# A change to a kernel

A Trainium2 kernel in raw Bass. Each change is traced through the code before it is run; then its result is given, and at the end why.

## The inputs

From the reference program:

~~~python
kernel_name = 'mk_sandwich_d1_jaxref_r4_7a4c79'
_drawn_inputs = setup_inputs
def setup_inputs(seed: int=0):
    np.random.seed(seed)
    _w = jnp.asarray
    def _L0_attn_setup():
        import jax, jax.numpy as jnp
        import numpy as np
        B, N, D = (8, 256, 256)
        H = 16
        HD = D // H
        key = jax.random.key(seed)
        ks = jax.random.split(key, 5)
        s = 0.02
        return {'x': jax.random.normal(ks[0], (B, N, D), dtype=jnp.float32), 'w_attn': jax.random.normal(ks[1], (D, 3 * D), dtype=jnp.float32) * s, 'b_attn': jnp.zeros((3 * D,), dtype=jnp.float32), 'w_proj': jax.random.normal(ks[2], (D, D), dtype=jnp.float32) * s, 'b_proj': jnp.zeros((D,), dtype=jnp.float32)}
    _L0_attn_in = _L0_attn_setup()
    def _L0_ffn_setup():
        import jax, jax.numpy as jnp
        import numpy as np
        D_IN, D_HID = (256, 1024)
        def _ternary(key, shape):
            return jax.random.randint(key, shape, -1, 2).astype(jnp.float32)
        def _tlin(x, w, s):
            return jnp.einsum('bsi,oi->bso', x, w) * s
        key = jax.random.key(seed)
        ks = jax.random.split(key, 12)
        inv = lambda fan: 1.0 / np.sqrt(fan).astype(np.float32)
        return {'x': jax.random.normal(ks[0], (4, 512, D_IN), dtype=jnp.float32), 'w1_w': _ternary(ks[1], (D_HID, D_IN)), 'w1_s': jax.random.uniform(ks[2], (D_HID,), dtype=jnp.float32) * inv(D_IN), 'w2_w': _ternary(ks[3], (D_HID, D_IN)), 'w2_s': jax.random.uniform(ks[4], (D_HID,), dtype=jnp.float32) * inv(D_IN), 'h1_w': _ternary(ks[5], (D_HID, D_HID)), 'h1_s': jax.random.uniform(ks[6], (D_HID,), dtype=jnp.float32) * inv(D_HID), 'h2_w': _ternary(ks[7], (D_HID, D_HID)), 'h2_s': jax.random.uniform(ks[8], (D_HID,), dtype=jnp.float32) * inv(D_HID), 'w3_w': _ternary(ks[9], (D_IN, D_HID)), 'w3_s': jax.random.uniform(ks[10], (D_IN,), dtype=jnp.float32) * inv(D_HID)}
    _L0_ffn_in = _L0_ffn_setup()
    _d = {'L0_attn_x': _L0_attn_in['x'], 'L0_attn_w_attn': _L0_attn_in['w_attn'], 'L0_attn_b_attn': _L0_attn_in['b_attn'], 'L0_attn_w_proj': _L0_attn_in['w_proj'], 'L0_attn_b_proj': _L0_attn_in['b_proj'], 'L0_ffn_w1_w': _L0_ffn_in['w1_w'], 'L0_ffn_w1_s': _L0_ffn_in['w1_s'], 'L0_ffn_w2_w': _L0_ffn_in['w2_w'], 'L0_ffn_w2_s': _L0_ffn_in['w2_s'], 'L0_ffn_h1_w': _L0_ffn_in['h1_w'], 'L0_ffn_h1_s': _L0_ffn_in['h1_s'], 'L0_ffn_h2_w': _L0_ffn_in['h2_w'], 'L0_ffn_h2_s': _L0_ffn_in['h2_s'], 'L0_ffn_w3_w': _L0_ffn_in['w3_w'], 'L0_ffn_w3_s': _L0_ffn_in['w3_s']}
    _x0 = _d['L0_attn_x']
    _d['L0_attn_x'] = jax.random.normal(jax.random.fold_in(jax.random.key(seed), 1), (1, 4096, 256), dtype=_x0.dtype)
    del _x0
    return _d
def setup_inputs(seed=0):
    import zlib
    import numpy as np
    out = dict(_drawn_inputs(seed))
    spreads = {'L0_attn_b_attn': (0.0, 0.1), 'L0_attn_b_proj': (0.0, 0.1)}
    factors = {}
    for name, (base, spread) in spreads.items():
        noise = np.random.default_rng([zlib.crc32(name.encode()), seed]).standard_normal(out[name].shape)
        drawn = base * np.exp(spread * noise) if base else spread * noise
        out[name] = jnp.asarray(drawn.astype(out[name].dtype))
    for name, factor in factors.items():
        out[name] = (out[name] * factor).astype(out[name].dtype)
    return out
~~~

## The kernel

This version passes the check below. Parts that the changes do not touch are left out, as marked.

~~~python
from contextlib import ExitStack
import concourse.bass as bass
from concourse import mybir
F32 = mybir.dt.float32
BF = mybir.dt.bfloat16
FR = mybir.dt.float32r
I32 = mybir.dt.int32
ALU = mybir.AluOpType
ACT = mybir.ActivationFunctionType
AX = mybir.AxisListType
T = 4096
D = 256
H = 16
HD = 16
F = 1024
CW = 512
NC = T // CW
GH = 4
NG = H // GH
SLOTS = 4
PBN = 8
STB = [0, 1, 2]
MXB = [3, 4, 5]
OUB = [6, 7]
MARGIN = 3
NEG = -1.0e30
EPS = 1e-5
KPART = [0, 0, 1, 0, 2, 1]
QPART = [0, 1, 0, 2, 0, 1]
ROWS = 96
# ... lines 31 to 34 left out
class Program:
# ... lines 36 to 38 left out
    def put(self, engine, make, wait=(), inc=None, general=False):
        wait = [w for w in wait if w is not None]
        step = None
        if inc is not None:
            step = 16 if engine == "sync" or isinstance(make, Dma) else 1
            inc.n += step
        self.queues[engine].append((make, wait, inc, step, general))
        return (inc, inc.n) if inc is not None else None
    def branch(self, flag, ready):
# ... lines 48 to 50 left out
        queue = self.queues[engine]
# ... lines 52 to 63 left out
    def emit(self, e, queue, reached):
        for make, wait, inc, step, _ in queue:
            for sem, value in wait:
                if reached.get(id(sem), 0) < value:
# ... lines 68 to 70 left out
            if inc is not None:
                ins.then_inc(inc.handle, step)
class Dma:
    def __init__(self, dst, src):
        self.dst, self.src = (a.bitcast(F32) if a.dtype == FR else a for a in (dst, src))
    def __call__(self, e):
        return e.dma_start(self.dst, self.src)
def build(nc, x, w_attn, b_attn, b_qk, w_proj, b_proj, w1t, w1_s, w2t, w2_s, h1t, h1_s, h2t, h2_s,
          w3t, w3_s, ident, out):
    scr = nc.dram_tensor("qk_parts", (3, 2 * D, T), BF, kind="Internal").ap()
    mscr = nc.dram_tensor("row_max", (NG * NC, 3, GH * CW), BF, kind="Internal").ap()
    oscr = nc.dram_tensor("attn_out", (D, T), F32, kind="Internal").ap()
    dscr = nc.dram_tensor("attn_den", (H, T), F32, kind="Internal").ap()
    ctx = ExitStack()
    with ctx:
        def sb(name, shape, dt=F32):
            return ctx.enter_context(nc.sbuf_tensor(name, shape, dt))
        def sem(name):
            return Count(ctx.enter_context(nc.semaphore(name)))
        base = -(-nc.sbuf_base // 32) * 32
        sb("area", [128, 18432 + 16384 + 8192 + 8704])
        def at(name, first, n, dt=F32):
            return nc.alloc_sbuf_tensor_at(name, [128, n], dt, offset=base + 4 * first)
        A0, A1, A2, A3 = 0, 18432, 18432 + 16384, 18432 + 16384 + 8192
        r4 = at("r4", A0, 18432)
        r1 = at("r1", A1, 16384)
        r2 = at("r2", A2, 8192)
        V = at("V", A3, 8704)[:, :].rearrange("p (t h d) -> p t h d", t=T // 128, h=H)
        wres = at("wres", A0, 14336, FR)
        tail = at("tail", A0 + 14336, 3072)
# ... lines 101 to 110 left out
        flag = sb("flag", [1, 1])
        idf = sb("idf", [128, 128])
        idb = sb("idb", [128, 128], BF)
        mask_q = sb("mask_q", [128, 128], BF)
        mask_k = sb("mask_k", [128, 128], BF)
        wa = r2[:, 4096:5632].rearrange("p (k n) -> p k n", k=2)
        ba = sb("ba", [128, 4])
        bv = sb("bv", [128, D])
        stats = sb("stats", [128, 4, 6])
        mv = sb("mv", [128, 4, 2])
        ve = sb("ve", [128, 4])
        rstd = sb("rstd", [128, 4])
        half = sb("half", [128, 4])
# ... lines 124 to 127 left out
        ps = ctx.enter_context(nc.psum_tensor("ps", [128, 8, 512], F32))
        KS = r1[:, :].bitcast(BF).rearrange("p (b h t) -> p b h t", b=2, h=GH)
        QS = r2[:, 0:4096].bitcast(BF).rearrange("p (s h t) -> p s h t", s=SLOTS, h=GH)
        PB = r2[:, 4096:8192].rearrange("p (n t) -> p n t", n=PBN)
        P = Program()
        put = P.put
# ... lines 134 to 136 left out
        t_id = put("sync", Dma(idf[:, :], ident), inc=s_id)
# ... lines 138 to 140 left out
        t_w = put("sync", Dma(bv[:, :], b_attn[2 * D:3 * D].rearrange("(a n) -> a n", a=1)
                              .to_broadcast([128, D])), inc=s_w)
# ... lines 143 to 148 left out
        t_c = put("vector", lambda e: e.tensor_copy(idb[:, :], idf[:, :]), [t_id], s_c)
# ... lines 150 to 158 left out
        s_st = sem("s_st")
        s_pw = sem("s_pw")
        def norm_scale(tiles, ready):
            for i, a in enumerate(tiles):
                t = put("vector", lambda e, i=i, a=a: e.bn_stats(stats[:, i, :], a), ready, s_st)
            for i in range(4):
                t1 = put("vector", lambda e, i=i: e.bn_aggr(mv[:, i, :], stats[:, i, :]), [t], s_st)
            t2 = put("vector", lambda e: e.tensor_scalar(ve[:, :], mv[:, :, 0:2].rearrange(
                "p i c -> p c i")[:, 1, :], EPS, None, ALU.add), [t1], s_st)
            return put("gpsimd", lambda e: e.tensor_tensor(rstd[:, :], ve[:, :], half[:, :],
                       ALU.pow), [t2], s_pw)
        def cut(buf):
            o = buf * 9216
            v = r4[:, o:o + 9216]
            return dict(
                X=v[:, 0:1024].rearrange("p (i d) -> p i d", i=4),
                XT=v[:, 1024:2048].rearrange("p (k t) -> p k t", k=2),
                T0=v[:, 2048:4096].rearrange("p (f t) -> p f t", f=4),
                R=v[:, 4096:6144].rearrange("p (f t) -> p f t", f=4),
                TP=[v[:, 6144 + 1024 * i:7168 + 1024 * i].bitcast(BF)
                    .rearrange("p (f t) -> p f t", f=4) for i in range(3)])
        bufs = [cut(0), cut(1)]
        s_x = [sem("s_x0"), sem("s_x1")]
        s_xn = sem("s_xn")
        s_tr = sem("s_tr")
        s_xt = sem("s_xt")
        s_qk = sem("s_qk")
        s_t0 = sem("s_t0")
        s_pt = sem("s_pt")
        s_v = sem("s_v")
        s_ve = sem("s_ve")
        s_scr = sem("s_scr")
        s_ksl = [sem(f"s_k{g}") for g in range(NG)]
        s_ql = [sem(f"s_q{s}") for s in range(SLOTS)]
        xn_done, parts_done, scr_done, xt_done, t_pv = {}, {}, {}, {}, {}
        bank_free = [t_c] * 8
        scr_sems = [sem("s_scr0"), sem("s_scr1")]
        xload = {}
        def load_x(c):
            b = bufs[c % 2]
            xload[c] = put("sync", Dma(b["X"], x[c * CW:(c + 1) * CW, :].rearrange(
                "(i p) d -> p i d", p=128)), [xn_free.get(c - 2)], s_x[c % 2])
        xn_free = {}
        def load_k(g, c, wait):
            last = None
            for i in range(6):
                last = put("sync", Dma(
                    KS[16 * i:16 * i + 16, g % 2, :, c * CW:(c + 1) * CW],
                    scr[KPART[i], D + 64 * g:D + 64 * g + 64, c * CW:(c + 1) * CW].rearrange(
                        "(h d) t -> d h t", d=HD)), wait, s_ksl[g])
            return last
        kload = {}
        load_x(0)
        load_x(1)
        for c in range(NC):
            b = bufs[c % 2]
            t_r = norm_scale([b["X"][:, i, :] for i in range(4)], [xload[c]])
            for i in range(4):
                t_xn = put("vector", lambda e, b=b, i=i: e.tensor_scalar(
                    b["X"][:, i, :], b["X"][:, i, :], mv[:, i, 0:1], rstd[:, i:i + 1],
                    ALU.subtract, ALU.mult), [t_r], s_xn)
            for k in range(2):
                for i in range(4):
                    t_tr = put("tensor", lambda e, b=b, k=k, i=i: e.transpose(
                        ps[:, k, 128 * i:128 * i + 128], b["X"][:, i, 128 * k:128 * k + 128],
                        idf[:, :]), [t_xn, bank_free[k], t_id], s_tr)
            xn_free[c] = t_tr
            for k in range(2):
                t_xt = put("scalar", lambda e, b=b, k=k: e.copy(b["XT"][:, k, :], ps[:, k, :]),
                           [t_tr, t_pv.get(c - 2)], s_xt)
                bank_free[k] = t_xt
            if c + 2 < NC:
                load_x(c + 2)
            for f in range(4):
                for k in range(2):
                    t_qk = put("tensor", lambda e, b=b, f=f, k=k: e.matmul(
                        ps[:, 2 + f % 2, :], wa[:, k, 128 * f:128 * f + 128], b["XT"][:, k, :],
                        start=(k == 0), stop=(k == 1)), [t_xt, t_w, bank_free[2 + f % 2]],
                        s_qk if k else None)
                t_t0 = put("scalar", lambda e, b=b, f=f: e.activation(
                    b["T0"][:, f, :], ps[:, 2 + f % 2, :], ACT.Identity, bias=ba[:, f:f + 1]),
                    [t_qk, parts_done.get(c - 2)], s_t0)
                bank_free[2 + f % 2] = t_t0
                put("vector", lambda e, b=b, f=f: e.tensor_copy(
                    b["TP"][0][:, f, :], b["T0"][:, f, :]), [t_t0, scr_done.get(c - 2)], s_pt)
            for i in range(4):
                for k in range(2):
                    t_v = put("tensor", lambda e, b=b, i=i, k=k: e.matmul(
                        ps[:, 4 + i % 2, 0:D], b["XT"][:, k, 128 * i:128 * i + 128],
                        wa[:, k, 2 * D:3 * D], start=(k == 0), stop=(k == 1)),
                        [bank_free[4 + i % 2]], s_v if k else None)
                bank_free[4 + i % 2] = put("vector", lambda e, c=c, i=i: e.tensor_tensor(
                    V[:, 4 * c + i, :, 0:HD], ps[:, 4 + i % 2, 0:D].rearrange(
                        "p (h d) -> p h d", h=H), bv[:, :].rearrange("p (h d) -> p h d", h=H),
                    ALU.add), [t_v, t_w], s_ve)
            t_pv[c] = t_v
            t_a = (s_pt, s_pt.n)
            for f in range(4):
                t_b = put("vector", lambda e, b=b, f=f: e.tensor_tensor(
                    b["R"][:, f, :], b["T0"][:, f, :], b["TP"][0][:, f, :], ALU.subtract),
                    [t_a], s_pt)
            for f in range(4):
                t_d = put("vector", lambda e, b=b, f=f: e.tensor_copy(
                    b["TP"][1][:, f, :], b["R"][:, f, :]), [t_b], s_pt)
            for f in range(4):
                parts_done[c] = put("vector", lambda e, b=b, f=f: e.tensor_tensor(
                    b["TP"][2][:, f, :], b["R"][:, f, :], b["TP"][1][:, f, :], ALU.subtract),
                    [t_d], s_pt)
            for i in range(3):
                scr_done[c] = put("sync", Dma(
                    scr[i].rearrange("(f p) t -> p f t", p=128)[:, :, c * CW:(c + 1) * CW],
                    b["TP"][i]), [t_a, parts_done[c]], scr_sems[c % 2])
            kload[0, c] = (0, [scr_done[c]])
        for g in range(2):
            for c in range(NC):
                t_k = load_k(g, c, [scr_done[c]])
            kload[g] = t_k
        units = []
        for g in range(NG):
            order = range(NC) if g % 2 == 0 else range(NC - 1, -1, -1)
            units += [(g, c) for c in order]
        s_ap = sem("s_ap")
        s_mx = sem("s_mx")
        s_mt = sem("s_mt")
# ... lines 283 to 287 left out
        s_pv = sem("s_pv")
        s_oc = sem("s_oc")
        s_os = [sem("s_os0"), sem("s_os1")]
        OB = tail[:, 1024:2048].rearrange("p (b t) -> p b t", b=2)
        qload, mload, st_done, os_done = {}, {}, {}, {}
        ms_done, mw_done = {}, {}
        ap_free = [bank_free[b] for b in MXB]
        st_free = [bank_free[b] for b in STB]
        pb_free = [None] * PBN
        o_free = [t_c, t_c]
        npiece = 0
        scr_all = [scr_done[NC - 2], scr_done[NC - 1]]
        def load_q(u):
            g, c = units[u]
            s = u % SLOTS
            for i in range(6):
                qload[u] = put("sync", Dma(
                    QS[16 * i:16 * i + 16, s, :, :],
                    scr[QPART[i], 64 * g:64 * g + 64, c * CW:(c + 1) * CW].rearrange(
                        "(h d) t -> d h t", d=HD)), [*scr_all, st_done.get(u - SLOTS)], s_ql[s])
        def piece(u, h, qt, k):
            nonlocal npiece
            g, c = units[u]
            b = npiece % len(MXB)
            npiece += 1
            n = CW if k < c else 128 * (qt + 1)
            bank = ps[:, MXB[b], :]
            lhs = QS[0:ROWS, u % SLOTS, h, 128 * qt:128 * qt + 128]
            rhs = KS[0:ROWS, g % 2, h, CW * k:CW * k + n]
            diag = k == c
            t = put("tensor", lambda e: e.matmul(bank[:, 0:n], lhs, rhs, start=True,
                    stop=not diag), [ap_free[b], qload[u], kload[g], *scr_all],
                    None if diag else s_ap)
            if diag:
                t = put("tensor", lambda e: e.matmul(bank[:, n - 128:n], idb[:, :], mask_q[:, :],
                        start=False, stop=True), [t_mask, t_c], s_ap)
            dst = mp[:, u % 2, 4 * h + qt, k:k + 1]
            ap_free[b] = put("vector", lambda e: e.tensor_reduce(dst, bank[:, 0:n], AX.X, ALU.max),
                             [t], s_mx)
        def row_max(u):
            nonlocal npiece
            g, c = units[u]
            b = npiece % len(MXB)
            npiece += 1
            bank = ps[:, MXB[b], :]
            t = put("vector", lambda e: e.tensor_reduce(mm[:, :], mp[:, u % 2, :, 0:c + 1], AX.X,
                    ALU.max), [(s_mx, s_mx.n), (s_mt, s_mt.n)], s_ms)
            t = put("tensor", lambda e: e.transpose(bank[0:16, 0:128], mm[:, :], idf[:, :]),
                    [t, ap_free[b]], s_mt)
            t = put("vector", lambda e: e.tensor_scalar(m1[:, 0, :], bank[0:16, 0:128], -1.0, None,
                    ALU.mult), [t, mw_done.get(u - 1)], s_ms)
            t = put("vector", lambda e: e.scalar_tensor_tensor(
                out=mr[:, :], in0=bank[0:16, 0:128], scalar=-1.0, in1=m1[:, 0, :], op0=ALU.mult,
                op1=ALU.subtract), [t], s_ms)
            ap_free[b] = t
            t = put("vector", lambda e: e.tensor_copy(m1[:, 1, :], mr[:, :]), [t], s_ms)
            t = put("vector", lambda e: e.tensor_tensor(m1[:, 2, :], mr[:, :], m1[:, 1, :],
                    ALU.subtract), [t], s_ms)
            mw_done[u] = put("sync", Dma(mscr[u].rearrange("i (p q) -> p i q", q=128), m1[:, :, :]),
                             [t], s_mw[u % 2])
            s = u % SLOTS
            mload[u] = put("sync", Dma(QS[ROWS:ROWS + 3, s, :, :].rearrange("i h t -> i (h t)"),
                           mscr[u]), [mw_done[u], st_done.get(u - SLOTS)], s_mr[s])
        nst = 0
        def scores(u, kt, h):
            nonlocal nst
            g, c = units[u]
            off = 128 * max(0, kt - 4 * c)
            b = nst % len(STB)
            pb = nst % PBN
            nst += 1
            bank = ps[:, STB[b], :]
            diag = kt >= 4 * c
            lhs = KS[0:ROWS + 3, g % 2, h, 128 * kt:128 * kt + 128]
            rhs = QS[0:ROWS + 3, u % SLOTS, h, off:CW]
            t = put("tensor", lambda e: e.matmul(bank[:, off:CW], lhs, rhs, start=True,
                    stop=not diag), [st_free[b], mload[u], qload[u], kload[g]],
                    None if diag else s_sT)
            if diag:
                t = put("tensor", lambda e: e.matmul(bank[:, off:off + 128], idb[:, :],
                        mask_k[:, :], start=False, stop=True), [t_mask], s_sT)
            st_done[u] = t
            st_free[b] = put("scalar", lambda e: e.activation(PB[:, pb, off:CW], bank[:, off:CW],
                             ACT.Exp, scale=HD ** -0.5), [t, pb_free[pb]], s_ex)
            return st_free[b], pb
        def values(u, kt, done):
            g, c = units[u]
            off = 128 * max(0, kt - 4 * c)
            o = ps[:, OUB[u % 2], :]
            for h in range(GH):
                ex, pb = done[h]
                t = put("tensor", lambda e, h=h, pb=pb: e.matmul(
                    o[32 * h:32 * h + HD + 1, off:CW], V[:, kt, GH * g + h, :],
                    PB[:, pb, off:CW], start=(kt == 0), stop=(kt == 4 * c + 3),
                    tile_position=(0, 32 * h)), [done[-1][0], o_free[u % 2]],
                    s_pv if h == 3 else None)
            for ex, pb in done:
                pb_free[pb] = t
            return t
        def flush(u, t):
            g, c = units[u]
            ob = OB[:, u % 2, :]
            t = put("scalar", lambda e: e.copy(ob, ps[:, OUB[u % 2], :]),
                    [t, *os_done.get(u - 2, [])], s_oc)
            o_free[u % 2] = t
            for h in range(GH):
                put("sync", Dma(oscr[16 * (GH * g + h):16 * (GH * g + h) + 16,
                                     c * CW:(c + 1) * CW], ob[32 * h:32 * h + 16, :]),
                    [t], s_os[u % 2])
                z = put("sync", Dma(dscr[GH * g + h:GH * g + h + 1, c * CW:(c + 1) * CW],
                                    ob[32 * h + 16:32 * h + 17, :]), [t], s_os[u % 2])
            os_done[u] = [z]
        def row_max_pieces():
            for u, (g, c) in enumerate(units):
                for h in range(GH):
                    for qt in range(4):
                        for k in range(c + 1):
                            piece(u, h, qt, k)
                            if (h, qt, k) == (GH - 1, 3, c):
                                row_max(u)
                            yield
# ... lines 409 to 413 left out
        WP = tail[:, 0:512].rearrange("p (k n) -> p k n", k=2)
        S1 = tail[:, 512:520]
        S2 = tail[:, 520:528]
        G1 = tail[:, 528:536]
        G2 = tail[:, 536:544]
        STG = [tail[:, 2048 + 512 * i:2560 + 512 * i] for i in range(2)]
        LO = wst[:, 0:512]
        HI = wst[:, 512:1024]
        h2hi = nc.dram_tensor("h2_hi", (F, F), F32, kind="Internal").ap()
        lows = {n: nc.dram_tensor(f"low_{n}", shape, F32, kind="Internal").ap()
# ... lines 424 to 429 left out
        s_wd = sem("s_wd")
        s_we = sem("s_we")
        s_wl = sem("s_wl")
        free4 = [*scr_all, parts_done[NC - 1], (s_tr, s_tr.n), t_pv[NC - 1]]
        def split_weights():
            n = 0
            abs_done, lo_out, hi_out = {}, None, None
            put("sync", Dma(WP, w_proj.rearrange("(k p) n -> p k n", p=128)), free4, s_wl)
            for dst, src in ((S1, w1_s), (S2, w2_s), (G1, h1_s), (G2, h2_s)):
                put("sync", Dma(dst, src), free4, s_wl)
            for name, src, res in (("w1", w1t, W1), ("w2", w2t, W2), ("h1", h1t, H1),
                                   ("h2", h2t, None), ("w3", w3t, W3)):
                K, N = src.shape
                kk, nn = max(1, 512 // N), min(512, N)
                for k in range(0, K // 128, kk):
                    for j in range(0, N, nn):
                        def part(a):
                            return a.rearrange("(k p) n -> p k n", p=128)[:, k:k + kk, j:j + nn]
                        def flat(a):
                            return a.rearrange("p (k n) -> p k n", k=kk)
                        stage = STG[n % 2]
                        hi = flat(HI) if res is None else res[:, k:k + kk, j:j + nn]
                        t = put("sync", Dma(flat(stage), part(src)),
                                [*free4, abs_done.get(n - 2)], s_wx[n % 2])
                        yield
                        th = put("scalar", lambda e, hi=hi, st=stage: e.copy(hi, flat(st)),
                                 [t, *free4, hi_out if res is None else None], s_wh)
                        yield
                        tl = put("gpsimd", lambda e, hi=hi, st=stage: e.tensor_tensor(
                            flat(LO), flat(st), hi, ALU.subtract), [th, lo_out, (s_wa, s_wa.n)], s_wb)
                        lo_out = put("sync", Dma(part(lows[name]), flat(LO)), [tl], s_wd)
                        if res is None:
                            hi_out = put("sync", Dma(part(h2hi), flat(HI)), [th], s_we)
                        yield
                        abs_done[n] = put("scalar", lambda e, n=n, st=stage: e.activation(
                            st, LO, ACT.Abs, accum_out=acc[:, n:n + 1]), [tl], s_wa)
                        n += 1
                        yield
            self_done.extend([abs_done[n - 1], lo_out, hi_out])
# ... lines 469 to 471 left out
        begin = [sum(length[:u]) for u in range(len(units))]
        def wanted(t):
            return sum(4 * n * min(max((t - (b - n - MARGIN)) / n, 0), 1)
                       for b, n in zip(begin, length))
        for u in range(min(SLOTS, len(units))):
            load_q(u)
        pieces = row_max_pieces()
        queued = step = 0
        late = None
        for u in range(len(units)):
            if u and u + SLOTS - 1 < len(units):
                load_q(u + SLOTS - 1)
            if u % NC == 0 and 2 <= u // NC + 1 < NG:
                for c in range(NC):
                    kload[u // NC + 1] = load_k(u // NC + 1, c, [st_done[u - 1], *scr_all])
            for kt in range(length[u]):
                while queued < wanted(step):
                    next(pieces, None)
                    queued += 1
                goal = wanted(step + 1)
                done = []
                for h in range(GH):
                    done.append(scores(u, kt, h))
                    while queued < goal - (3 - h) * (goal - wanted(step)) / 4:
                        next(pieces, None)
                        queued += 1
                if late is not None:
                    t_last = values(*late)
                    if late[1] == length[late[0]] - 1:
                        flush(late[0], t_last)
                late = (u, kt, done)
                step += 1
                if step > 24 and step % 2:
                    next(split, None)
        for _ in split:
            pass
# ... lines 508 to 510 left out
        attn = [*os_done[u_last - 1], *os_done[u_last]]
        pe_end = t_last
        XX = [late3[:, 1024 * b:1024 + 1024 * b].rearrange("p (i d) -> p i d", i=4)
              for b in range(2)]
        YY = late3[:, 2048:3072].rearrange("p (i d) -> p i d", i=4)
        OT = late3[:, 3072:4096].rearrange("p (k t) -> p k t", k=2)
        ZZ = late3[:, 3072:4096].rearrange("p (i d) -> p i d", i=4)
        BP = late3[:, 4096:4352]
        S3 = late3[:, 4352:4608]
        DN = tail[:, 1024:2048].rearrange("p (k t) -> p k t", k=2)
        SG = [tail[:, 2048 + 512 * b:2560 + 512 * b] for b in range(2)]
        XT = [[xtr[:, 2048 * b + 1024 * i:2048 * b + 1024 * i + 1024].rearrange(
            "p (k t) -> p k t", k=2) for i in range(2)] for b in range(2)]
        HA = [har[:, 4096 * i:4096 * i + 4096].rearrange("p (k t) -> p k t", k=8) for i in range(2)]
        HB = [hbr[:, 4096 * i:4096 * i + 4096].rearrange("p (k t) -> p k t", k=8) for i in range(2)]
        WL = wlr[:, :]
        for dst, src in ((BP, b_proj), (S3, w3_s)):
# ... lines 528 to 551 left out
        s_in = [sem("s_in0"), sem("s_in1")]
# ... lines 553 to 565 left out
        s_out = [sem("s_o0"), sem("s_o1")]
        last_exp = (s_ex, s_ex.n)
        fin = (s_oc, s_oc.n)
        bank = {b: [last_exp, fin, *ap_free, pe_end] for b in range(8)}
        on_done, pj_done, y_free, t3_done, l1_done, out_done = {}, {}, {}, {}, {}, {}
        ot_free = [pe_end]
        in_done = {}
        def load_in(c):
            for k in range(2):
# ... lines 575 to 577 left out
                for h in range(8):
                    put("sync", Dma(DN[16 * h:16 * h + 16, k, :],
                                    dscr[8 * k + h:8 * k + h + 1, c * CW:(c + 1) * CW]
                                    .to_broadcast([16, CW])), [on_done.get(c - 1)], s_in[c % 2])
            in_done[c] = put("sync", Dma(XX[c % 2], x[c * CW:(c + 1) * CW, :].rearrange(
                "(i p) d -> p i d", p=128)), [out_done.get(c - 2)], s_in[c % 2])
        def front_a(c):
            X, Y = XX[c % 2], YY
            t = put("vector", lambda e: e.reciprocal(DN, DN), [in_done[c]], s_on)
            on_done[c] = t = put("vector", lambda e: e.tensor_tensor(OT, OT, DN, ALU.mult), [t], s_on)
            for i in range(4):
                b = 4 + i % 2
                for k in range(2):
                    tp = put("tensor", lambda e, b=b, i=i, k=k: e.matmul(
                        ps[:, b, 0:D], OT[:, k, 128 * i:128 * i + 128], WP[:, k, :],
                        start=(k == 0), stop=(k == 1)), [t, t_wl, *bank[b]], s_pj if k else None)
                ty = put("vector", lambda e, b=b, i=i: e.tensor_tensor(
                    Y[:, i, :], ps[:, b, 0:D], BP, ALU.add), [tp, t3_done.get(c - 1)], s_y)
                bank[b] = [ty]
            pj_done[c] = tp
            tr = norm_scale([Y[:, i, :] for i in range(4)], [ty])
            for i in range(4):
                t = put("vector", lambda e, i=i: e.tensor_scalar(
                    Y[:, i, :], Y[:, i, :], mv[:, i, 0:1], rstd[:, i:i + 1], ALU.subtract,
                    ALU.mult), [tr], s_y)
            t = put("vector", lambda e: e.tensor_tensor(X, X, Y, ALU.add), [t], s_x1)
            tr = norm_scale([X[:, i, :] for i in range(4)], [t])
            for i in range(4):
                t = put("vector", lambda e, i=i: e.tensor_scalar(
                    Y[:, i, :], X[:, i, :], mv[:, i, 0:1], rstd[:, i:i + 1], ALU.subtract,
                    ALU.mult), [tr], s_y)
            y_free[c] = t
# ... lines 610 to 628 left out
        def product(name, W, m, src, nk, wait):
# ... lines 630 to 634 left out
            for k in range(nk):
                put("tensor", lambda e, k=k: e.matmul(ps[:, b, :], W[:, k, ms], src[0][:, k, :],
                    start=(k == 0), stop=False), [*wait(k), *bank[b]])
                tw = put("tensor", lambda e, k=k: e.matmul(ps[:, b, :], low[:, k, :],
                         src[0][:, k, :], start=False, stop=False), [tl],
# ... lines 640 to 643 left out
            return b, t
        def two_parts(a, dst, m, wait):
            th = put("vector", lambda e: e.tensor_copy(dst[0][:, m, :], a), wait, s_sp)
            return put("vector", lambda e: e.tensor_tensor(dst[1][:, m, :], a, dst[0][:, m, :],
                       ALU.subtract), [th], s_sp)
        nsg = 0
        def layer1(c):
# ... lines 651 to 667 left out
            return done
        def layer(name, W, S, src, dst, ready, free, s):
            nonlocal nsg
            done = []
# ... lines 672 to 681 left out
        def layer4(c, ready):
            X = XX[c % 2]
# ... lines 684 to 748 left out
def kernel(**inputs):
# ... lines 750 to 771 left out
    args = [nc.dram_tensor(k, v.shape, mb.dt.from_np(v.dtype), kind="ExternalInput").ap()
            for k, v in arrays.items()]
    out = nc.dram_tensor("out_0", (T, D), F32, kind="ExternalOutput").ap()
# ... lines 775 to 778 left out
~~~

## The check

Each version is built for the chip and then run in the instruction-level simulator with its race detector on. The run must end, and the outputs must be finite and agree with the reference within bounds. A version can fail by a data race, a semaphore race, a deadlock, NaN or inf, wrong values, a read of memory that it has not written, or a refusal by the build. The simulator fills memory that was never written with NaN and refuses most reads of bytes that still belong to an earlier tile. The race detector takes semaphore waits and drains, with what follows from them, as order. Queue order serves between TensorE's matmuls and transposes, except in the row-tile case below; on another engine it does not order a compute instruction's write after an earlier compute instruction's read, whatever the distance. It also counts as data races, when nothing orders them, two engines on one PSUM bank and 32-partition quadrant, reads included; two matmuls from different row tiles of one tiling mode into one bank and quadrant; and two Pool instructions in which different Q7 cores both read or both write the same 16 partitions, the cores being counted from each operand's start partition. A wait on an engine's compute instruction covers its earlier compute instructions. Most reads of SBUF or PSUM bytes last written under another tensor's name are refused, padding included.

## Change 1, to the kernel above

~~~diff
--- before.py
+++ after.py
@@ -22,6 +22,7 @@
 STB = [0, 1, 2]
 MXB = [3, 4, 5]
 OUB = [6, 7]
+PAHEAD = 2
 MARGIN = 3
 NEG = -1.0e30
 EPS = 1e-5
@@ -113,7 +114,7 @@
         idb = sb("idb", [128, 128], BF)
         mask_q = sb("mask_q", [128, 128], BF)
         mask_k = sb("mask_k", [128, 128], BF)
-        wa = r2[:, 4096:5632].rearrange("p (k n) -> p k n", k=2)
+        wa = r4[:, 16384:17920].rearrange("p (k n) -> p k n", k=2)
         ba = sb("ba", [128, 4])
         bv = sb("bv", [128, D])
         stats = sb("stats", [128, 4, 6])
@@ -168,16 +169,15 @@
             return put("gpsimd", lambda e: e.tensor_tensor(rstd[:, :], ve[:, :], half[:, :],
                        ALU.pow), [t2], s_pw)
         def cut(buf):
-            o = buf * 9216
-            v = r4[:, o:o + 9216]
+            v = r4[:, 7168 * buf:7168 * buf + 7168]
             return dict(
                 X=v[:, 0:1024].rearrange("p (i d) -> p i d", i=4),
                 XT=v[:, 1024:2048].rearrange("p (k t) -> p k t", k=2),
                 T0=v[:, 2048:4096].rearrange("p (f t) -> p f t", f=4),
-                R=v[:, 4096:6144].rearrange("p (f t) -> p f t", f=4),
-                TP=[v[:, 6144 + 1024 * i:7168 + 1024 * i].bitcast(BF)
+                TP=[v[:, 4096 + 1024 * i:5120 + 1024 * i].bitcast(BF)
                     .rearrange("p (f t) -> p f t", f=4) for i in range(3)])
         bufs = [cut(0), cut(1)]
+        RR = r4[:, 14336:16384].rearrange("p (f t) -> p f t", f=4)
         s_x = [sem("s_x0"), sem("s_x1")]
         s_xn = sem("s_xn")
         s_tr = sem("s_tr")
@@ -187,92 +187,133 @@
         s_pt = sem("s_pt")
         s_v = sem("s_v")
         s_ve = sem("s_ve")
-        s_scr = sem("s_scr")
         s_ksl = [sem(f"s_k{g}") for g in range(NG)]
         s_ql = [sem(f"s_q{s}") for s in range(SLOTS)]
-        xn_done, parts_done, scr_done, xt_done, t_pv = {}, {}, {}, {}, {}
-        bank_free = [t_c] * 8
+        parts_done, scr_done, t_pv, v_done, xn_free, xt_done = {}, {}, {}, {}, {}, {}
         scr_sems = [sem("s_scr0"), sem("s_scr1")]
-        xload = {}
+        xload, kload = {}, {}
+        ring_free = [t_c] * len(MXB)
+        taken = 0
+        def take():
+            nonlocal taken
+            r = taken % len(MXB)
+            taken += 1
+            return r, ps[:, MXB[r], :]
         def load_x(c):
             b = bufs[c % 2]
             xload[c] = put("sync", Dma(b["X"], x[c * CW:(c + 1) * CW, :].rearrange(
                 "(i p) d -> p i d", p=128)), [xn_free.get(c - 2)], s_x[c % 2])
-        xn_free = {}
         def load_k(g, c, wait):
-            last = None
             for i in range(6):
-                last = put("sync", Dma(
+                kload[g, c] = put("sync", Dma(
                     KS[16 * i:16 * i + 16, g % 2, :, c * CW:(c + 1) * CW],
                     scr[KPART[i], D + 64 * g:D + 64 * g + 64, c * CW:(c + 1) * CW].rearrange(
                         "(h d) t -> d h t", d=HD)), wait, s_ksl[g])
-            return last
-        kload = {}
-        load_x(0)
-        load_x(1)
-        for c in range(NC):
+        def turned_input(c):
             b = bufs[c % 2]
-            t_r = norm_scale([b["X"][:, i, :] for i in range(4)], [xload[c]])
             for i in range(4):
-                t_xn = put("vector", lambda e, b=b, i=i: e.tensor_scalar(
+                t = put("vector", lambda e, i=i: e.bn_stats(stats[:, i, :], b["X"][:, i, :]),
+                        [xload[c]], s_st)
+                yield
+            for i in range(4):
+                t1 = put("vector", lambda e, i=i: e.bn_aggr(mv[:, i, :], stats[:, i, :]), [t], s_st)
+            yield
+            t2 = put("vector", lambda e: e.tensor_scalar(ve[:, :], mv[:, :, 0:2].rearrange(
+                "p i c -> p c i")[:, 1, :], EPS, None, ALU.add), [t1], s_st)
+            t_r = put("gpsimd", lambda e: e.tensor_tensor(rstd[:, :], ve[:, :], half[:, :],
+                      ALU.pow), [t2], s_pw)
+            for _ in range(3):
+                yield
+            for i in range(4):
+                t_xn = put("vector", lambda e, i=i: e.tensor_scalar(
                     b["X"][:, i, :], b["X"][:, i, :], mv[:, i, 0:1], rstd[:, i:i + 1],
                     ALU.subtract, ALU.mult), [t_r], s_xn)
+                yield
             for k in range(2):
+                r, bank = take()
                 for i in range(4):
-                    t_tr = put("tensor", lambda e, b=b, k=k, i=i: e.transpose(
-                        ps[:, k, 128 * i:128 * i + 128], b["X"][:, i, 128 * k:128 * k + 128],
-                        idf[:, :]), [t_xn, bank_free[k], t_id], s_tr)
+                    t_tr = put("tensor", lambda e, k=k, i=i, bank=bank: e.transpose(
+                        bank[:, 128 * i:128 * i + 128], b["X"][:, i, 128 * k:128 * k + 128],
+                        idf[:, :]), [t_xn, ring_free[r], t_id], s_tr)
+                xt_done[c] = ring_free[r] = put("scalar", lambda e, k=k, bank=bank: e.copy(
+                    b["XT"][:, k, :], bank), [t_tr, t_pv.get(c - 2)], s_xt)
+                yield
             xn_free[c] = t_tr
-            for k in range(2):
-                t_xt = put("scalar", lambda e, b=b, k=k: e.copy(b["XT"][:, k, :], ps[:, k, :]),
-                           [t_tr, t_pv.get(c - 2)], s_xt)
-                bank_free[k] = t_xt
             if c + 2 < NC:
                 load_x(c + 2)
-            for f in range(4):
-                for k in range(2):
-                    t_qk = put("tensor", lambda e, b=b, f=f, k=k: e.matmul(
-                        ps[:, 2 + f % 2, :], wa[:, k, 128 * f:128 * f + 128], b["XT"][:, k, :],
-                        start=(k == 0), stop=(k == 1)), [t_xt, t_w, bank_free[2 + f % 2]],
-                        s_qk if k else None)
-                t_t0 = put("scalar", lambda e, b=b, f=f: e.activation(
-                    b["T0"][:, f, :], ps[:, 2 + f % 2, :], ACT.Identity, bias=ba[:, f:f + 1]),
-                    [t_qk, parts_done.get(c - 2)], s_t0)
-                bank_free[2 + f % 2] = t_t0
-                put("vector", lambda e, b=b, f=f: e.tensor_copy(
-                    b["TP"][0][:, f, :], b["T0"][:, f, :]), [t_t0, scr_done.get(c - 2)], s_pt)
-            for i in range(4):
-                for k in range(2):
-                    t_v = put("tensor", lambda e, b=b, i=i, k=k: e.matmul(
-                        ps[:, 4 + i % 2, 0:D], b["XT"][:, k, 128 * i:128 * i + 128],
-                        wa[:, k, 2 * D:3 * D], start=(k == 0), stop=(k == 1)),
-                        [bank_free[4 + i % 2]], s_v if k else None)
-                bank_free[4 + i % 2] = put("vector", lambda e, c=c, i=i: e.tensor_tensor(
-                    V[:, 4 * c + i, :, 0:HD], ps[:, 4 + i % 2, 0:D].rearrange(
-                        "p (h d) -> p h d", h=H), bv[:, :].rearrange("p (h d) -> p h d", h=H),
-                    ALU.add), [t_v, t_w], s_ve)
-            t_pv[c] = t_v
-            t_a = (s_pt, s_pt.n)
-            for f in range(4):
-                t_b = put("vector", lambda e, b=b, f=f: e.tensor_tensor(
-                    b["R"][:, f, :], b["T0"][:, f, :], b["TP"][0][:, f, :], ALU.subtract),
-                    [t_a], s_pt)
-            for f in range(4):
-                t_d = put("vector", lambda e, b=b, f=f: e.tensor_copy(
-                    b["TP"][1][:, f, :], b["R"][:, f, :]), [t_b], s_pt)
-            for f in range(4):
-                parts_done[c] = put("vector", lambda e, b=b, f=f: e.tensor_tensor(
-                    b["TP"][2][:, f, :], b["R"][:, f, :], b["TP"][1][:, f, :], ALU.subtract),
-                    [t_d], s_pt)
+        def projections(c):
+            b = bufs[c % 2]
+            t0, t1, t2, t3 = {}, {}, {}, {}
+            for n in range(8):
+                if n < 4:
+                    r, bank = take()
+                    for k in range(2):
+                        t = put("tensor", lambda e, f=n, k=k, bank=bank: e.matmul(
+                            bank, wa[:, k, 128 * f:128 * f + 128], b["XT"][:, k, :],
+                            start=(k == 0), stop=(k == 1)), [xt_done[c], t_w, ring_free[r]],
+                            s_qk if k else None)
+                    t0[n] = ring_free[r] = put("scalar", lambda e, f=n, bank=bank: e.activation(
+                        b["T0"][:, f, :], bank, ACT.Identity, bias=ba[:, f:f + 1]),
+                        [t, parts_done.get(c - 2)], s_t0)
+                    yield
+                if 4 <= n and n % 2 == 0:
+                    r, bank = take()
+                    for i in (n - 4, n - 3):
+                        half_bank = bank[:, 256 * (i % 2):256 * (i % 2) + 256]
+                        for k in range(2):
+                            t = put("tensor", lambda e, i=i, k=k, o=half_bank: e.matmul(
+                                o, b["XT"][:, k, 128 * i:128 * i + 128], wa[:, k, 2 * D:3 * D],
+                                start=(k == 0), stop=(k == 1)), [ring_free[r]],
+                                s_v if k else None)
+                    for i in (n - 4, n - 3):
+                        v_done[c] = put("vector", lambda e, i=i, o=bank[
+                            :, 256 * (i % 2):256 * (i % 2) + 256]: e.tensor_tensor(
+                            V[:, 4 * c + i, :, 0:HD], o.rearrange("p (h d) -> p h d", h=H),
+                            bv[:, :].rearrange("p (h d) -> p h d", h=H), ALU.add), [t, t_w], s_ve)
+                    ring_free[r] = v_done[c]
+                    t_pv[c] = t
+                    yield
+                if 1 <= n < 5:
+                    f = n - 1
+                    t1[f] = put("vector", lambda e, f=f: e.tensor_copy(
+                        b["TP"][0][:, f, :], b["T0"][:, f, :]), [t0[f], scr_done.get(c - 2)], s_pt)
+                    yield
+                if 2 <= n < 6:
+                    f = n - 2
+                    t2[f] = put("vector", lambda e, f=f: e.tensor_tensor(
+                        RR[:, f, :], b["T0"][:, f, :], b["TP"][0][:, f, :], ALU.subtract),
+                        [t1[f]], s_pt)
+                    yield
+                if 3 <= n < 7:
+                    f = n - 3
+                    t3[f] = put("vector", lambda e, f=f: e.tensor_copy(
+                        b["TP"][1][:, f, :], RR[:, f, :]), [t2[f]], s_pt)
+                    yield
+                if 4 <= n < 8:
+                    f = n - 4
+                    parts_done[c] = put("vector", lambda e, f=f: e.tensor_tensor(
+                        b["TP"][2][:, f, :], RR[:, f, :], b["TP"][1][:, f, :], ALU.subtract),
+                        [t3[f]], s_pt)
+                    yield
             for i in range(3):
                 scr_done[c] = put("sync", Dma(
                     scr[i].rearrange("(f p) t -> p f t", p=128)[:, :, c * CW:(c + 1) * CW],
-                    b["TP"][i]), [t_a, parts_done[c]], scr_sems[c % 2])
-            kload[0, c] = (0, [scr_done[c]])
-        for g in range(2):
+                    b["TP"][i]), [parts_done[c]], scr_sems[c % 2])
+            load_k(0, c, [scr_done[c]])
+            load_q(c)
+            load_k(1, c, [scr_done[c]])
+        def inputs():
+            yield from turned_input(0)
             for c in range(NC):
-                t_k = load_k(g, c, [scr_done[c]])
-            kload[g] = t_k
+                ahead = turned_input(c + 1) if c + 1 < NC else iter(())
+                for _ in projections(c):
+                    yield
+                    next(ahead, None)
+                for _ in ahead:
+                    yield
+                yield "chunk"
+        load_x(0)
+        load_x(1)
         units = []
         for g in range(NG):
             order = range(NC) if g % 2 == 0 else range(NC - 1, -1, -1)
@@ -291,12 +332,9 @@
         OB = tail[:, 1024:2048].rearrange("p (b t) -> p b t", b=2)
         qload, mload, st_done, os_done = {}, {}, {}, {}
         ms_done, mw_done = {}, {}
-        ap_free = [bank_free[b] for b in MXB]
-        st_free = [bank_free[b] for b in STB]
+        st_free = [t_c for b in STB]
         pb_free = [None] * PBN
         o_free = [t_c, t_c]
-        npiece = 0
-        scr_all = [scr_done[NC - 2], scr_done[NC - 1]]
         def load_q(u):
             g, c = units[u]
             s = u % SLOTS
@@ -304,42 +342,36 @@
                 qload[u] = put("sync", Dma(
                     QS[16 * i:16 * i + 16, s, :, :],
                     scr[QPART[i], 64 * g:64 * g + 64, c * CW:(c + 1) * CW].rearrange(
-                        "(h d) t -> d h t", d=HD)), [*scr_all, st_done.get(u - SLOTS)], s_ql[s])
+                        "(h d) t -> d h t", d=HD)), [scr_done[c], st_done.get(u - SLOTS)], s_ql[s])
         def piece(u, h, qt, k):
-            nonlocal npiece
             g, c = units[u]
-            b = npiece % len(MXB)
-            npiece += 1
             n = CW if k < c else 128 * (qt + 1)
-            bank = ps[:, MXB[b], :]
+            b, bank = take()
             lhs = QS[0:ROWS, u % SLOTS, h, 128 * qt:128 * qt + 128]
             rhs = KS[0:ROWS, g % 2, h, CW * k:CW * k + n]
             diag = k == c
             t = put("tensor", lambda e: e.matmul(bank[:, 0:n], lhs, rhs, start=True,
-                    stop=not diag), [ap_free[b], qload[u], kload[g], *scr_all],
+                    stop=not diag), [ring_free[b], qload[u], kload[g, k]],
                     None if diag else s_ap)
             if diag:
                 t = put("tensor", lambda e: e.matmul(bank[:, n - 128:n], idb[:, :], mask_q[:, :],
                         start=False, stop=True), [t_mask, t_c], s_ap)
             dst = mp[:, u % 2, 4 * h + qt, k:k + 1]
-            ap_free[b] = put("vector", lambda e: e.tensor_reduce(dst, bank[:, 0:n], AX.X, ALU.max),
+            ring_free[b] = put("vector", lambda e: e.tensor_reduce(dst, bank[:, 0:n], AX.X, ALU.max),
                              [t], s_mx)
         def row_max(u):
-            nonlocal npiece
             g, c = units[u]
-            b = npiece % len(MXB)
-            npiece += 1
-            bank = ps[:, MXB[b], :]
+            b, bank = take()
             t = put("vector", lambda e: e.tensor_reduce(mm[:, :], mp[:, u % 2, :, 0:c + 1], AX.X,
                     ALU.max), [(s_mx, s_mx.n), (s_mt, s_mt.n)], s_ms)
             t = put("tensor", lambda e: e.transpose(bank[0:16, 0:128], mm[:, :], idf[:, :]),
-                    [t, ap_free[b]], s_mt)
+                    [t, ring_free[b]], s_mt)
             t = put("vector", lambda e: e.tensor_scalar(m1[:, 0, :], bank[0:16, 0:128], -1.0, None,
                     ALU.mult), [t, mw_done.get(u - 1)], s_ms)
             t = put("vector", lambda e: e.scalar_tensor_tensor(
                 out=mr[:, :], in0=bank[0:16, 0:128], scalar=-1.0, in1=m1[:, 0, :], op0=ALU.mult,
                 op1=ALU.subtract), [t], s_ms)
-            ap_free[b] = t
+            ring_free[b] = t
             t = put("vector", lambda e: e.tensor_copy(m1[:, 1, :], mr[:, :]), [t], s_ms)
             t = put("vector", lambda e: e.tensor_tensor(m1[:, 2, :], mr[:, :], m1[:, 1, :],
                     ALU.subtract), [t], s_ms)
@@ -361,7 +393,7 @@
             lhs = KS[0:ROWS + 3, g % 2, h, 128 * kt:128 * kt + 128]
             rhs = QS[0:ROWS + 3, u % SLOTS, h, off:CW]
             t = put("tensor", lambda e: e.matmul(bank[:, off:CW], lhs, rhs, start=True,
-                    stop=not diag), [st_free[b], mload[u], qload[u], kload[g]],
+                    stop=not diag), [st_free[b], mload[u], qload[u], kload[g, kt // 4]],
                     None if diag else s_sT)
             if diag:
                 t = put("tensor", lambda e: e.matmul(bank[:, off:off + 128], idb[:, :],
@@ -379,7 +411,7 @@
                 t = put("tensor", lambda e, h=h, pb=pb: e.matmul(
                     o[32 * h:32 * h + HD + 1, off:CW], V[:, kt, GH * g + h, :],
                     PB[:, pb, off:CW], start=(kt == 0), stop=(kt == 4 * c + 3),
-                    tile_position=(0, 32 * h)), [done[-1][0], o_free[u % 2]],
+                    tile_position=(0, 32 * h)), [done[-1][0], o_free[u % 2], v_done[kt // 4]],
                     s_pv if h == 3 else None)
             for ex, pb in done:
                 pb_free[pb] = t
@@ -430,8 +462,9 @@
         s_wd = sem("s_wd")
         s_we = sem("s_we")
         s_wl = sem("s_wl")
-        free4 = [*scr_all, parts_done[NC - 1], (s_tr, s_tr.n), t_pv[NC - 1]]
         def split_weights():
+            free4 = [scr_done[NC - 2], scr_done[NC - 1], parts_done[NC - 1], (s_tr, s_tr.n),
+                     t_pv[NC - 1]]
             n = 0
             abs_done, lo_out, hi_out = {}, None, None
             put("sync", Dma(WP, w_proj.rearrange("(k p) n -> p k n", p=128)), free4, s_wl)
@@ -473,35 +506,56 @@
         def wanted(t):
             return sum(4 * n * min(max((t - (b - n - MARGIN)) / n, 0), 1)
                        for b, n in zip(begin, length))
-        for u in range(min(SLOTS, len(units))):
-            load_q(u)
         pieces = row_max_pieces()
-        queued = step = 0
+        chunks = inputs()
+        ends = [-15, -10] + [2 * c * c - 2 * c - 7 - PAHEAD for c in range(2, NC)]
+        per = 60
+        chunk = in_chunk = queued = 0
+        def advance(upto):
+            nonlocal chunk, in_chunk, queued
+            t = min(advance.at, upto)
+            while True:
+                while chunk < NC:
+                    first = ends[chunk - 1] if chunk else -40
+                    if in_chunk >= per * (t - first) / (ends[chunk] - first) and t < ends[chunk]:
+                        break
+                    if next(chunks) == "chunk":
+                        chunk, in_chunk = chunk + 1, 0
+                    else:
+                        in_chunk += 1
+                while queued < wanted(t):
+                    next(pieces)
+                    queued += 1
+                if t >= upto:
+                    break
+                t = min(t + 0.1, upto)
+            advance.at = t
+        advance.at = -40
+        step = 0
         late = None
+        unloaded = []
         for u in range(len(units)):
-            if u and u + SLOTS - 1 < len(units):
-                load_q(u + SLOTS - 1)
-            if u % NC == 0 and 2 <= u // NC + 1 < NG:
-                for c in range(NC):
-                    kload[u // NC + 1] = load_k(u // NC + 1, c, [st_done[u - 1], *scr_all])
+            if u and NC <= u + SLOTS - 1 < len(units):
+                unloaded.append(u + SLOTS - 1)
             for kt in range(length[u]):
-                while queued < wanted(step):
-                    next(pieces, None)
-                    queued += 1
-                goal = wanted(step + 1)
+                while unloaded and chunk == NC:
+                    load_q(unloaded.pop(0))
+                advance(step)
+                g = u // NC + 1
+                k = step - begin[NC * (g - 1)]
+                if 2 <= g < NG and k % 8 == 0 and k < 8 * NC:
+                    load_k(g, k // 8, [st_done[NC * (g - 1) - 1]])
                 done = []
                 for h in range(GH):
                     done.append(scores(u, kt, h))
-                    while queued < goal - (3 - h) * (goal - wanted(step)) / 4:
-                        next(pieces, None)
-                        queued += 1
+                    advance(step + (h + 1) / 4)
                 if late is not None:
                     t_last = values(*late)
                     if late[1] == length[late[0]] - 1:
                         flush(late[0], t_last)
                 late = (u, kt, done)
                 step += 1
-                if step > 24 and step % 2:
+                if step > 84 and step % 2:
                     next(split, None)
         for _ in split:
             pass
@@ -566,7 +620,7 @@
         s_out = [sem("s_o0"), sem("s_o1")]
         last_exp = (s_ex, s_ex.n)
         fin = (s_oc, s_oc.n)
-        bank = {b: [last_exp, fin, *ap_free, pe_end] for b in range(8)}
+        bank = {b: [last_exp, fin, *ring_free, pe_end] for b in range(8)}
         on_done, pj_done, y_free, t3_done, l1_done, out_done = {}, {}, {}, {}, {}, {}
         ot_free = [pe_end]
         in_done = {}
~~~

### Trace

1. The hunks, in order.
   - `PAHEAD = 2` is new.
   - `wa` moves from `r2[4096:5632]` to `r4[16384:17920]`.
   - `cut` shrinks to 7168 words per buffer, and one shared `RR` takes `r4[14336:16384]`.
   - `s_scr` and `bank_free` go. A ring `take()` over banks 3, 4, 5 serves the input stage, the pieces and `row_max`.
   - `load_k` stores `kload[g, c]`, still on `s_ksl[g]`.
   - The chunk loop becomes the generators `turned_input`, `projections` and `inputs`. The two V products of a pair share one bank.
   - `load_q` waits for `scr_done[c]`, `piece` for `kload[g, k]`, `scores` for `kload[g, kt // 4]`, and `values` for `v_done[kt // 4]`.
   - `free4` is formed inside `split_weights`.
   - `advance` paces chunks and pieces. The split starts after step 84.
   - The final `bank` dictionary uses `ring_free`.

2. Pacing. `ends` is -15, -10, then for c = 2..7: -5, 3, 15, 31, 51, 75. Units of group 0 have length 4(c+1) and begin at 2c(c+1): 0, 4, 12, 24, ..., 112. Pieces of unit c open at b - n - 3: -7, -7, -3, 5, ..., 77. Each chunk therefore ends before its unit's pieces open: -15 against -7, 3 against 5, and 75 against 77. `load_q(c)` with c = 4..7 reads `st_done.get(c - 4)`. Unit 0 scores are put at steps 0..3 and chunk 4 ends at 15. Unit 3 scores end at step 39 and chunk 7 ends at 75. The keys exist in time, and no wait points forward in the queues.

3. Statistics sharing. Does `bn_stats` of chunk c+1 overwrite `stats` while `bn_aggr` of chunk c reads it? Between them on the vector queue stands `t_xn` of chunk c with wait `t_r`. That is a Pool instruction that waited for `t2`, which waited for `t1`, so the aggregation is done. `mv` is rewritten by `bn_aggr`, which waits for the last new `bn_stats`; that wait covers the earlier `t_xn`. `rstd` is rewritten after `t2`, which covers its vector readers. Ordered.

4. Parts pipeline. `RR` is reused by every chunk. The write waits for `t1[f]`, a vector semaphore value from an instruction queued after all the previous chunk's `RR` readers. `T0` waits for `parts_done.get(c - 2)`, `TP[0]` for `scr_done.get(c - 2)`, and `XT` for `t_pv.get(c - 2)`. Within the input stage these close.

5. PSUM. Two V groups fill columns 0:256 and 256:512 of one bank, one complete group after the other. By the Trainium skill's PSUM page a second start clears bits and not data, and the first group has nothing more to add. The vector adds wait for the last product. Ring banks hand over through `ring_free[r]`. No collision there.

6. K loads. The new key is an intermediate count. `kload[g, c] = put("sync", Dma(...), wait, s_ksl[g])` runs six times, each adding 16. For g = 0: chunk 0 gives 96, chunk 1 gives 192, chunk 7 gives 768. The old code kept only the final 768 as `kload[g]`. Now `piece(0, h, qt, 0)` waits for `s_k0 >= 96`. Can another increment meet that wait? `load_k(0, 1, [scr_done[1]])` adds to the same `s_k0`.

7. Is the load of chunk 1 ordered after the six loads of chunk 0, or after the wait at 96? Its only wait is `scr_done[1]`, a chain of `parts_done[1]`, T0 of chunk 1 and XT of chunk 1. None of these reads `s_k0`. Unit 0's pieces are put at t of about -7, after chunk 1's loads were put by -10, so nothing makes those loads follow the wait. Both sets are issued on sync, and the DMA page of the Trainium skill says that completion is not FIFO per issuing engine. It also says that two DMAs in flight on one semaphore can pass a wait before the earlier one has landed. So increments from (0, 1) can fill the 96 while rows of (0, 0) are still moving.

8. Middle and last trips. `piece` of unit 2 waits for `kload[0, 1]` = 192, and chunk 2's loads add to the same `s_k0`. For g = 2 the loads are spaced eight steps apart, all with wait `st_done[NC * (g - 1) - 1]`; again no load waits for an earlier one's count. The last value, 768, is unambiguous. Other DMA semaphores, such as `s_x`, `scr_sems`, `s_ql`, `s_mr` and `s_os`, are split per slot, with a wait between reuses. `s_ksl` is split per group only, not per chunk.

9. Memory under `RR` and `OB`. `tail` starts at word 14336, so `OB = tail[1024:2048]` is area words 15360..16383. `RR[:, 2]` is 14336 + 1024 = 15360..15871 and `RR[:, 3]` is 15872..16383. These are exactly `OB` buffers 0 and 1. Does their use overlap in time? `flush(0)` is put at step 4, chunk 4's parts run through steps 3..15, and flushes 1..4 fall before chunk 7 ends at 75. The scalar copy into `OB` waits only for `t` and `os_done.get(u - 2)`. The DMAs reading `OB` have no tie to the later vector writes of `RR[:, 2]`. This is a data race under two names, and it may also spoil data.

10. Moved `wa`: its words 16384..17407 lie over `tail[2048:3072]`, the `STG` buffers. These are first loaded after step 84, behind `free4` with `t_pv[NC - 1]`, which is queued after every reader of `wa`. That overlap closes. `PB` in `r2` no longer shares with `wa`. `WP` over `RR` is held by `parts_done[NC - 1]`.

11. Weighing. Two faults stand on every schedule. The wait at 96 on `s_k0` belongs to unit 0's first piece, before any attention score. The `OB`/`RR` overlap needs `flush(0)`, after four steps of scores. The semaphore fault is met first, and a data race is the second candidate. The forecast is a semaphore race on `s_ksl`.

Verdict before the run: it fails with a semaphore race (chance of passing: 3 in 100).

### Result

The version failed with a data race.

~~~text
RaceCondition: Single-core race (core 0)
WRITE(r4_49) without proper synchronization with prior op READ(tail_54) that updates s_os0 to 16, but this WRITE only waited on s_os0 >= 0. The prior op is SDMA packets on HWDGE queue of SP (qSPDynamicHW) engines 0,1,2,3,4,5,6,7,8,9,10,11,12,13,14,15 (#99 on engine 0).
Prior Instruction I-182 :  SP DMACopy wait:S[s_oc]>=1 out=[dt.float32@attn_out_set:[[4096, 16], [1, 512]]] in=[dt.float32@tail_54_set+1024:[[3072, 16], [1, 512]]] queue=qSPDynamicHW mode=Copy oob_is_err=True cce_op=AluOpType.bypass single_packet=False ant_dge_precooked=True  update:S[s_os0]+=16
Current Instruction I-25019 : DVE TensorTensor wait:S[s_pt]>=68 out=[dt.float32@r4_49_set+15360:[[18432, 128], [1, 512]]] in=[dt.float32@r4_49_set+3072:[[18432, 128], [1, 512]], dt.bfloat16@r4_49_set+9216:[[36864, 128], [1, 512]]] op=AluOpType.subtract  update:S[s_pt]++1
~~~

## Trying a fix

Step 9 found it: `r4_49` +15360 is `RR[:, 2]`, `tail_54` +1024 is `OB` buffer 0, and `s_pt>=68` is chunk 4's `t1[2]`. The residue needs bytes outside `OB`; `T0` itself serves. Steps 6 to 8 also require separate K-load semaphores.

~~~diff
--- before.py
+++ after.py
@@ -178,5 +178,4 @@
                     .rearrange("p (f t) -> p f t", f=4) for i in range(3)])
         bufs = [cut(0), cut(1)]
-        RR = r4[:, 14336:16384].rearrange("p (f t) -> p f t", f=4)
         s_x = [sem("s_x0"), sem("s_x1")]
         s_xn = sem("s_xn")
@@ -188,5 +187,5 @@
         s_v = sem("s_v")
         s_ve = sem("s_ve")
-        s_ksl = [sem(f"s_k{g}") for g in range(NG)]
+        s_ksl = {(g, c): sem(f"s_k{g}_{c}") for g in range(NG) for c in range(NC)}
         s_ql = [sem(f"s_q{s}") for s in range(SLOTS)]
         parts_done, scr_done, t_pv, v_done, xn_free, xt_done = {}, {}, {}, {}, {}, {}
@@ -209,5 +208,5 @@
                     KS[16 * i:16 * i + 16, g % 2, :, c * CW:(c + 1) * CW],
                     scr[KPART[i], D + 64 * g:D + 64 * g + 64, c * CW:(c + 1) * CW].rearrange(
-                        "(h d) t -> d h t", d=HD)), wait, s_ksl[g])
+                        "(h d) t -> d h t", d=HD)), wait, s_ksl[g, c])
         def turned_input(c):
             b = bufs[c % 2]
@@ -282,5 +281,5 @@
                     f = n - 2
                     t2[f] = put("vector", lambda e, f=f: e.tensor_tensor(
-                        RR[:, f, :], b["T0"][:, f, :], b["TP"][0][:, f, :], ALU.subtract),
+                        b["T0"][:, f, :], b["T0"][:, f, :], b["TP"][0][:, f, :], ALU.subtract),
                         [t1[f]], s_pt)
                     yield
@@ -288,10 +287,10 @@
                     f = n - 3
                     t3[f] = put("vector", lambda e, f=f: e.tensor_copy(
-                        b["TP"][1][:, f, :], RR[:, f, :]), [t2[f]], s_pt)
+                        b["TP"][1][:, f, :], b["T0"][:, f, :]), [t2[f]], s_pt)
                     yield
                 if 4 <= n < 8:
                     f = n - 4
                     parts_done[c] = put("vector", lambda e, f=f: e.tensor_tensor(
-                        b["TP"][2][:, f, :], RR[:, f, :], b["TP"][1][:, f, :], ALU.subtract),
+                        b["TP"][2][:, f, :], b["T0"][:, f, :], b["TP"][1][:, f, :], ALU.subtract),
                         [t3[f]], s_pt)
                     yield
~~~

The input stage no longer touches 14336 to 16383. The in-place subtraction waits for `t1[f]`, the copy that read `T0`, and chunk c+2 rewrites `T0` only after `parts_done[c]`. Each K load now has its own semaphore, whose only wait is for all 96. The new cost is 28 more semaphores, which should fit. Left-out allocations or a hidden race in the later overlap of inputs and attention remain the main risk. Chance of passing: 84 in 100.

The patched version passed the check.

The run confirms that with `RR` gone the kernel passes; the patched version was not run on a chip. Subtracting in place in `T0` cures the fault and adds no order between the input stage and `flush`. It gives up no overlap and no part of the change beyond the `RR` buffer. The `s_ksl` hunk, at a cost of 28 semaphores, was not tested alone and is not proven. The printed code shows no further place to mend.

## Why change 1 failed

The deciding rule is a skill page's: engines run independently, and a DMA issued on sync is known to be done only by a full semaphore count that is waited for, its own or that of a later DMA queued behind it on the same engines.

In the passing kernel every `load_q` waited for `*scr_all`, so the input stage ended before any `flush`.

A chip is exposed as well: the DMAs of `flush(0)` are queued in step 4 and chunk 4's write of `RR[:, 2]` in step 5, with no wait between them, so the write can land before the DMAs have read `OB` (not run).

The trace in hindsight. Step 9 found the real cause. Step 11 misranked it: "The semaphore fault is met first". That took for granted that the checker reports the intermediate counts on `s_ksl[g]` at once.

The first run speaks against that: `flush(0)` comes after unit 0's scores, which follow its pieces and their waits on `s_k0`, yet the report was the data race. The patched version splits these semaphores, so its pass tells nothing more. Step 7 also went too far in saying that increments from (0, 1) can fill the 96 while rows of (0, 0) are still moving. Sync issues `load_k(0, 1, ...)` only after the full count of `scr_done[1]`, and those stores were queued after `load_k(0, 0, ...)`. Their outer dimension of 128 puts them on all 16 DMA engines. By the Trainium skill's DMA page an increment lands only after every earlier write of its engine, so on a chip that wait also covers the loads of chunk 0. An increment ordered after those that a wait counted is safe. The K loads of groups 2 and 3 wait only for `st_done` and have no such store wait of their own. Neither run settles whether their shared semaphore is a fault, so "require" in the try before the run was too strong.

What the printed code offered beforehand was a plain difference in certainty. The `OB`/`RR` overlap is exact in words and lacks any wait between the DMA read and the vector write. The semaphore fault rested on how completions of DMAs from one queue are modelled.

Steps 2 and 9 also took `ends` for the steps at which chunks finish. They are upper bounds: `projections` yields 22 times while `per` is 60, so chunks 1 to 7 are all put in under four tenths of their interval. Chunk 4's parts are put by about step 7.5, not through step 15, and chunk 7's by about step 60, not 75. `flush(4)`, in step 60, is therefore put after chunk 7's writes of `RR`, and step 9 was wrong to count it before them. The overlap stands all the same, since `flush(0)` comes before chunk 4's `t2[2]` in the program.

To carry over. When a stage that used to finish first is interleaved with a later one, add up the word ranges of every alias of the shared area and look for a wait between each overlapping pair. Rank such an overlap above a shared DMA semaphore whose fault depends on completion order.
